# Retiming of the late x-sign/xw groups inside block 0: fewer early groups, a three-unit stride, and new offsets for the five stages

A Trainium2 kernel in raw Bass, reviewed for correctness before it was run.

## The reference

~~~python
import numpy as np
import jax
import jax.numpy as jnp
def _softmax(x, axis=-1):
    return jax.nn.softmax(x, axis=axis)
def _gelu(x):
    return jax.nn.gelu(x, approximate=True)
def _silu(x):
    return jax.nn.silu(x)
def _sigmoid(x):
    return jax.nn.sigmoid(x)
def _layernorm(x, axis=-1, eps=1e-05):
    m = jnp.mean(x, axis=axis, keepdims=True)
    v = jnp.var(x, axis=axis, keepdims=True)
    return (x - m) / jnp.sqrt(v + eps)
def _scatter_add(tgt, idx, src, axis=0):
    return tgt.at[idx].add(src)
def _segment_sum(src, seg, n):
    return jax.ops.segment_sum(src, seg, n)
kernel_name = 'mk_adj_resnorm_d1_adj_r2_64b2d9'
def setup_inputs(seed: int=0):
    np.random.seed(seed)
    _w = jnp.asarray
    def _rec_inputs():
        import jax
        import jax.numpy as jnp
        _gk = jax.random.key(seed)
        x = -0.0002928 + 1 * jax.random.normal(jax.random.fold_in(_gk, 1), (8192, 256), jnp.float32)
        _a = jax.random.bernoulli(jax.random.fold_in(_gk, 2), 0.000244141, (8192, 8192))
        _a = jnp.logical_or(_a, jnp.eye(8192, dtype=bool))
        _af = _a.astype(jnp.float32)
        _af = _af * jax.random.uniform(jax.random.fold_in(_gk, 3), (8192, 8192), jnp.float32, 0.05, 1)
        adj = _af
        return (x, adj)
    x, adj = _rec_inputs()
    def _L0_gnn_setup():
        import jax, jax.numpy as jnp
        import numpy as np
        def _bin_sign(v):
            return jnp.sign(v)
        def _bin_sign_z(v):
            return jnp.maximum(jnp.sign(v), 0.0)
        key = jax.random.key(seed)
        k1, k2, k3 = jax.random.split(key, 3)
        N, D_IN, D_OUT = (4096, 256, 256)
        x = jax.random.normal(k1, (N, D_IN), dtype=jnp.float32)
        support = jax.random.uniform(k2, (N, N), dtype=jnp.float32)
        weight = jax.random.normal(k3, (D_OUT, D_IN), dtype=jnp.float32)
        return {'x': x, 'support': support, 'weight': weight}
    _L0_gnn_all = _L0_gnn_setup()
    _L0_gnn_in = {k: v for k, v in _L0_gnn_all.items() if k in ('weight',)}
    del _L0_gnn_all
    return {'x': x, 'adj': adj, 'L0_gnn_weight': _L0_gnn_in['weight']}
def reference(x, adj, L0_gnn_weight):
    import jax
    import jax.numpy as jnp
    def _L0_gnn_ref(x, support, weight):
        import jax, jax.numpy as jnp
        import numpy as np
        def _bin_sign(v):
            return jnp.sign(v)
        def _bin_sign_z(v):
            return jnp.maximum(jnp.sign(v), 0.0)
        bw = _bin_sign(weight)
        ba = _bin_sign_z(x)
        xw = ba @ bw.T
        out = support @ xw
        return jax.nn.relu(out)
    x = _layernorm(x + _L0_gnn_ref(x, adj, L0_gnn_weight), axis=-1)
    return x
_drawn_inputs = setup_inputs
def setup_inputs(seed=0):
    import zlib
    import numpy as np
    out = dict(_drawn_inputs(seed))
    spreads = {}
    factors = {}
    for name, (base, spread) in spreads.items():
        noise = np.random.default_rng([zlib.crc32(name.encode()), seed]).standard_normal(out[name].shape)
        drawn = base * np.exp(spread * noise) if base else spread * noise
        out[name] = jnp.asarray(drawn.astype(out[name].dtype))
    for name, factor in factors.items():
        out[name] = (out[name] * factor).astype(out[name].dtype)
    return out
~~~

## The kernel before

This version deadlocked:

~~~text
DeadlockException: Deadlock detected!
simulate(): machine quiescent with 20 timeline(s) still parked — deadlock:
  core 0 I-111: parked on SemWait { wait: SyncWait { sync_type: semaphore, id: 143, ant_name: Some("units_turned"), wait_mode: sem_ge_imm, wait_value: Some(4), wait_reg: None }, receive_overhead_ns: 0 }
  core 0 I-1910: parked on SemWait { wait: SyncWait { sync_type: semaphore, id: 106, ant_name: Some("x_loaded5"), wait_mode: sem_ge_imm, wait_value: Some(64), wait_reg: None }, receive_overhead_ns: 11 }
  core 0 I-2822: parked on SemWait { wait: SyncWait { sync_type: semaphore, id: 137, ant_name: Some("steps_made"), wait_mode: sem_ge_imm, wait_value: Some(11), wait_reg: None }, receive_overhead_ns: 12 }
  core 0 I-478: parked on SemWait { wait: SyncWait { sync_type: semaphore, id: 144, ant_name: Some("his_made"), wait_mode: sem_ge_imm, wait_value: Some(3), wait_reg: None }, receive_overhead_ns: 35 }
  core 0 I-480: parked on DeviceAcquire { device: Engine { engine: Pool, component: WAIT_STAGE }, role: OTHER, parts: DeviceParts { mask: 65535, mode: 0 } }
  core 0 I-482: parked on DeviceAcquire { device: Engine { engine: Pool, component: WAIT_STAGE }, role: OTHER, parts: DeviceParts { mask: 65535, mode: 0 } }
  core 0 I-484: parked on DeviceAcquire { device: Engine { engine: Pool, component: WAIT_STAGE }, role: OTHER, parts: DeviceParts { mask: 65535, mode: 0 } }
[cut]
~~~

~~~python
import concourse.bass as bass
from concourse import mybir
from contextlib import ExitStack
P = 128
Q = 32
G = P // Q
BANK = 512
def build(nc, x, adj, w, out):
    f32, f32r, bf16 = mybir.dt.float32, mybir.dt.float32r, mybir.dt.bfloat16
    ALU = mybir.AluOpType
    ACT = mybir.ActivationFunctionType
    N, D = x.shape
    MB = BANK
    NT = MB // Q
    MT = MB // P
    NBLK = N // MB
    PAIRS = NBLK // 2
    DH = D // P
    SLOTS = 4
    CH = 8
    KC = N // CH
    KG = KC // G
    KB = KG // Q
    UK = 2
    UE = UK * MB
    UPC = KB // UK
    UB = CH * UPC
    UP = 2 * UB
    RING = 6
    V_UNITS = 10
    TP = 4
    EPS = 1e-5
    UPP = 2
    PARTS = UB // UPP
    XPARTS = 8
    XK = CH * KB // XPARTS
    GK = 4
    GROUPS = CH * KB // GK
    UPG = GK // UK
    EARLY = 10
    TURNED = UPP
    STEP_BUFS = 2
    def late(g, delay):
        return 4 * (g - EARLY) + delay
    STEP, TURN, COPY, XW, XW_COPY = 1, 1, 4, 4, 8
    assert all(late(g, XW_COPY) < g * UPG for g in range(EARLY, GROUPS))
    PIECES = [(NBLK - 1, range(0, MT // 2)), (NBLK, range(MT // 2, MT))]
    kinds = ["V" if n % UB * V_UNITS % UB < V_UNITS else "P" for n in range(UP)]
    per_pair = {k: kinds.count(k) for k in "PV"}
    assert per_pair["P"] % TP == 0 and "VV" not in "".join(kinds + kinds[:1])
    def known_met(value):
        return isinstance(value, int) and value <= 0
    def in_pair(n):
        return kinds[:n].count(kinds[n])
    def ordinal(q, n):
        return q * per_pair[kinds[n]] + in_pair(n)
    def ring_slot(n):
        s = n % RING
        return s, n - RING if n >= RING else max(m for m in range(UP) if m % RING == s) - UP
    adj_v = adj.rearrange("(q h t i) (c g k) -> q h c g i t k", h=2, t=NT, i=Q, c=CH, g=G)
    x_turn = x.rearrange("(c g b j) d -> c g j b d", c=CH, g=G, b=KB)
    x_rows = x.rearrange("(q h m p) d -> q h p m d", h=2, m=MT, p=P)
    out_rows = out.rearrange("(q h m p) d -> q h p m d", h=2, m=MT, p=P)
    w_rows = w.rearrange("(a p) i -> p a i", p=P)
    ctx = ExitStack()
    with ctx:
        def sb(name, shape, dt):
            return ctx.enter_context(nc.sbuf_tensor(name, shape, dt))
        def sem(name):
            return ctx.enter_context(nc.semaphore(name))
        with nc.sbuf_tensor("x_sb", [P, CH * KB, D], f32) as x_sb:
            pass
        xw = sb("xw", [P, CH * KB, D], f32r)
        raw = sb("raw", [P, SLOTS, NT * KG], f32)
        turned = sb("turned", [P, TP, UE], f32)
        hi = sb("hi", [P, RING, UE], f32r)
        lo = sb("lo", [P, RING, UE], f32r)
        rows = sb("rows", [P, MT, D], f32)
        relu = sb("relu", [P, DH, MB], f32)
        ident = sb("ident", [P, P], f32)
        ident_b = sb("ident_b", [P, P], bf16)
        stats = sb("stats", [P, MT, 6], f32)
        mv = sb("mv", [P, MT, 2], f32)
        std = sb("std", [P, MT], f32)
        rstd = sb("rstd", [P, MT], f32)
        shift = sb("shift", [P, MT], f32)
        eps = sb("eps", [P, 1], f32)
        flat = [t.rearrange("p a b -> p (a b)") for t in (relu[:], rows[:])]
        step_x = flat[0].bitcast(bf16).rearrange("p (s k d) -> p s k d", s=STEP_BUFS, k=GK)
        step_xT = flat[1].bitcast(bf16).rearrange("p (s k a n) -> p s k a n", s=2, k=GK, a=DH)
        w_sb, w_neg = (flat[1][:, i * DH * D:(i + 1) * DH * D].rearrange("p (a i) -> p a i", a=DH) for i in range(2))
        sign_w = sb("sign_w", [P, DH, D], bf16)
        sign_wT = sb("sign_wT", [P, DH, D], bf16)
        ps = ctx.enter_context(nc.psum_tensor("ps", [P, 8 * BANK], f32))
        acc = [[ps[:, (2 * h + a) * BANK:(2 * h + a + 1) * BANK] for a in range(DH)] for h in range(2)]
        back = ps[:, 6 * BANK:8 * BANK].rearrange("p (m d) -> p m d", m=MT)
        turned_v = ps[:, 4 * BANK:6 * BANK]
        ps_xw = [ps[:, 2 * b * BANK:2 * (b + 1) * BANK].rearrange("p (k d) -> p k d", k=GK) for b in range(2)]
        xw_buf = [g % 2 if g < EARLY else 1 for g in range(GROUPS)]
        ps_xT = [ps[:, b * BANK:(b + 1) * BANK].bitcast(bf16).rearrange("p (k a n) -> p k a n", k=GK, a=DH)
                 for b in (6, 7)]
        ps_wT = ps[:, 4 * BANK:5 * BANK].bitcast(bf16)[:, 0:DH * D].rearrange("p (a d) -> p a d", a=DH)
        w_loaded = sem("w_loaded")
        x_loaded = [sem(f"x_loaded{i}") for i in range(XPARTS)]
        parts_loaded = [sem(f"parts_loaded{i}") for i in range(PARTS)]
        adj_loaded = [sem(f"adj_loaded{s}") for s in range(SLOTS)]
        rows_loaded = sem("rows_loaded")
        rows_stored = sem("rows_stored")
        zeroed = sem("zeroed")
        idents_made = sem("idents_made")
        w_negs = sem("w_negs")
        signs_made = sem("signs_made")
        signs_turned = sem("signs_turned")
        signs_copied = sem("signs_copied")
        steps_made = sem("steps_made")
        steps_turned = sem("steps_turned")
        steps_copied = sem("steps_copied")
        late_steps_copied = sem("late_steps_copied")
        xw_made = sem("xw_made")
        xw_copied = sem("xw_copied")
        units_turned = sem("units_turned")
        his_made = sem("his_made")
        p_los_made = sem("p_los_made")
        v_los_made = sem("v_los_made")
        units_used = sem("units_used")
        first_halves = sem("first_halves")
        relus_made = sem("relus_made")
        relus_turned = sem("relus_turned")
        sums_made = sem("sums_made")
        stats_made = sem("stats_made")
        mvs_made = sem("mvs_made")
        stds_made = sem("stds_made")
        rstds_made = sem("rstds_made")
        shifts_made = sem("shifts_made")
        blocks_done = sem("blocks_done")
        last_piece_done = sem("last_piece_done")
        block = ctx.enter_context(nc.Block())
        LOWER, UPPER = range(0, G // 2), range(G // 2, G)
        IN_TURNS = [g for both in zip(LOWER, UPPER) for g in both]
        def start_chunk(eng, q, h, c, quadrants):
            dst = raw[:, c % SLOTS, :].rearrange("p (t k) -> p t k", t=NT)
            for g in quadrants:
                eng.dma_start(dst[g * Q:(g + 1) * Q], adj_v[q, h, c, g]).then_inc(adj_loaded[c % SLOTS], 16)
        @block.sync
        def _(sp):
            sp.dma_start(w_sb, w_rows).then_inc(w_loaded, 16)
            def load_x(i):
                c, k = i * XK // KB, i * XK % KB
                for g in IN_TURNS:
                    sp.dma_start(x_sb[g * Q:(g + 1) * Q, i * XK:(i + 1) * XK],
                                 x_turn[c, g, :, k:k + XK]).then_inc(x_loaded[i], 16)
            def load_part(i):
                c, u = i * UPP // UPC, i * UPP % UPC
                k0, k1 = u * UK * Q, (u + UPP) * UK * Q
                dst = raw[:, c % SLOTS, :].rearrange("p (t k) -> p t k", t=NT)
                if c >= SLOTS:
                    sp.wait_ge(units_turned, (c - SLOTS) * UPC + u + UPP)
                for g in IN_TURNS:
                    sp.dma_start(dst[g * Q:(g + 1) * Q, :, k0:k1],
                                 adj_v[0, 0, c, g, :, :, k0:k1]).then_inc(parts_loaded[i], 16)
            def load_chunk(q, h, c):
                n = (q * 2 + h) * CH + c
                sp.wait_ge(units_turned, (n - SLOTS + 1) * UPC)
                start_chunk(sp, q, h, c, LOWER)
            def block_before(q, h):
                return (q, 0) if h else (q - 1, 1)
            def store_rows(q, h):
                sp.wait_ge(blocks_done, q * 2 + h + 1)
                sp.dma_start(out_rows[q, h], rows[:]).then_inc(rows_stored, 16)
            def load_rows(q, h):
                b = q * 2 + h
                if known_met(b):
                    sp.wait_ge(xw_made, GROUPS)
                else:
                    sp.wait_ge(rows_stored, b * 16)
                sp.dma_start(rows[:], x_rows[q, h]).then_inc(rows_loaded, 16)
            def load_block_0():
                early = EARLY * GK // XK
                for i in range(early - 1):
                    load_x(i)
                for i in range(PARTS):
                    for j in range(early, XPARTS):
                        if late(j * XK // GK, STEP) == i * UPP:
                            load_x(j)
                    load_part(i)
                    if i == 0:
                        load_x(early - 1)
            def load_block(q, h):
                for c in range(CH):
                    load_chunk(q, h, c)
                    if c == 2 and not known_met(q * 2 + h - 1):
                        store_rows(*block_before(*block_before(q, h)))
                    if c == 3:
                        load_rows(*block_before(q, h))
            load_block_0()
            load_block(0, 1)
            with sp.Fori(1, PAIRS) as q:
                for h in range(2):
                    load_block(q, h)
            store_rows(PAIRS - 1, 0)
            load_rows(PAIRS - 1, 1)
            for b, ms in PIECES:
                if b == NBLK - 1:
                    sp.wait_ge(blocks_done, NBLK)
                else:
                    sp.wait_ge(last_piece_done, 1)
                sp.dma_start(out_rows[PAIRS - 1, 1, :, ms[0]:ms[-1] + 1],
                             rows[:, ms[0]:ms[-1] + 1]).then_inc(rows_stored, 16)
            sp.wait_ge(rows_stored, (NBLK - 1 + len(PIECES)) * 16)
        @block.gpsimd
        def _(pool):
            pool.memset(ident[:], 0.0).then_inc(zeroed, 1)
            pool.memset(ident_b[:], 0.0).then_inc(zeroed, 1)
            pool.memset(eps[:], EPS).then_inc(idents_made, 1)
            pool.wait_ge(zeroed, 2)
            for m in (ident, ident_b):
                pool.affine_select(out=m[:], in_=m[:], compare_op=ALU.not_equal, fill=1.0, base=0,
                                   pattern=[[-1, P]], channel_multiplier=1).then_inc(idents_made, 1)
            def pair(q):
                for n in range(UP):
                    if kinds[n] != "P":
                        continue
                    t = in_pair(n) % TP
                    s, _ = ring_slot(n)
                    pool.wait_ge(his_made, q * UP + n + 1)
                    pool.tensor_tensor(lo[:, s], turned[:, t], hi[:, s].bitcast(f32),
                                       ALU.subtract).then_inc(p_los_made, 1)
            pair(0)
            with pool.Fori(1, PAIRS) as q:
                pair(q)
        @block.scalar
        def _(act):
            def copy_late_step(n):
                act.wait_ge(steps_turned, n + 1)
                act.wait_ge(xw_made, n - 1)
                act.activation(step_xT[:, n % 2], ps_xT[n % 2], ACT.Copy).then_inc(late_steps_copied, 1)
            def copy_xw(n):
                act.wait_ge(xw_made, n + 1)
                act.activation(xw[:, n * GK:(n + 1) * GK], ps_xw[xw_buf[n]], ACT.Copy).then_inc(xw_copied, 1)
            def make_hi(q, n):
                s, prev = ring_slot(n)
                act.wait_ge(units_turned, q * UP + n + 1)
                if not known_met(q * UP + prev + 1):
                    act.wait_ge(units_used, q * UP + prev + 1)
                t = in_pair(n)
                src = turned[:, t % TP] if kinds[n] == "P" else turned_v
                act.activation(hi[:, s], src, ACT.Copy).then_inc(his_made, 1)
            def make_relu(q, h):
                b = q * 2 + h
                act.wait_ge(first_halves, b + 1)
                if not known_met(b):
                    act.wait_ge(relus_turned, b * MT)
                for a in range(DH):
                    if a == 1:
                        act.wait_ge(units_used, (b + 1) * UB)
                    act.activation(relu[:, a], acc[h][a], ACT.Relu).then_inc(relus_made, 1)
            def make_std(b, ms):
                act.wait_ge(mvs_made, b + 1)
                act.activation(std[:, ms], mv[:, ms, 1], ACT.Sqrt, bias=eps[:]).then_inc(stds_made, 1)
            def normalise(b, m, last):
                act.wait_ge(shifts_made, b + 1)
                done = act.activation(rows[:, m], rows[:, m], ACT.Identity,
                                      bias=shift[:, m:m + 1], scale=rstd[:, m:m + 1])
                if last:
                    done.then_inc(blocks_done, 1)
            def ending(q, h, u):
                if u == RING - 1:
                    make_relu(q, h)
                if u == 18:
                    make_std(q * 2 + h, slice(0, MT))
                if 22 <= u < 22 + MT:
                    normalise(q * 2 + h, u - 22, u - 22 == MT - 1)
            def load_chunk_after(q, n):
                later, c = divmod(n // UPC + SLOTS, 2 * CH)
                in_block_0 = known_met(q) and n // UPC + SLOTS < CH
                beyond_the_end = isinstance(q, int) and q + later >= PAIRS
                if n % UPC == UPC - 1 and not in_block_0 and not beyond_the_end:
                    start_chunk(act, q + later, c // CH, c % CH, UPPER)
            def pair(q):
                for n in range(UP):
                    if not (known_met(q) and n < TURNED):
                        make_hi(q, n)
                        load_chunk_after(q, n)
                    for g in range(EARLY, GROUPS):
                        if known_met(q) and n == late(g, COPY):
                            copy_late_step(g)
                        if known_met(q) and n == late(g, XW_COPY):
                            copy_xw(g)
                    if n < UB and not known_met(q):
                        ending(q - 1, 1, n)
                    if n >= UB:
                        ending(q, 0, n - UB)
            act.wait_ge(idents_made, 3)
            for g in range(EARLY - XK // GK):
                copy_xw(g)
            for n in range(TURNED):
                make_hi(0, n)
            for g in range(EARLY - XK // GK, EARLY):
                copy_xw(g)
            pair(0)
            with act.Fori(1, PAIRS - 1) as q:
                pair(q)
            pair(PAIRS - 1)
            make_relu(PAIRS - 1, 1)
            for b, ms in PIECES:
                make_std(b, slice(ms[0], ms[-1] + 1))
            b, ms = PIECES[0]
            for m in ms:
                normalise(b, m, m == ms[-1])
        @block.vector
        def _(dve):
            dve.wait_ge(w_loaded, 16)
            dve.tensor_scalar(w_neg, w_sb, 0.0, None, ALU.is_lt).then_inc(w_negs, 1)
            dve.wait_ge(w_negs, 1)
            dve.scalar_tensor_tensor(out=sign_w[:], in0=w_sb, scalar=0.0, in1=w_neg,
                                     op0=ALU.is_gt, op1=ALU.subtract).then_inc(signs_made, 1)
            def make_step(n):
                dve.wait_ge(x_loaded[n * GK // XK], G * 16)
                if n >= STEP_BUFS:
                    dve.wait_ge(steps_turned, n - STEP_BUFS + 1)
                dve.tensor_scalar(step_x[:, n % STEP_BUFS], x_sb[:, n * GK:(n + 1) * GK], 0.0, None,
                                  ALU.is_gt).then_inc(steps_made, 1)
            def copy_step(n):
                dve.wait_ge(steps_turned, n + 1)
                if n >= 2:
                    dve.wait_ge(xw_made, n - 1)
                dve.tensor_copy(step_xT[:, n % 2], ps_xT[n % 2]).then_inc(steps_copied, 1)
            dve.wait_ge(signs_turned, 1)
            dve.tensor_copy(sign_wT[:], ps_wT).then_inc(signs_copied, 1)
            def turn(q, n):
                h, c, u = n // UB, n % UB // UPC, n % UPC
                s = c % SLOTS
                if known_met(q) and n < UB:
                    if n % UPP == 0:
                        dve.wait_ge(parts_loaded[n // UPP], G * 16)
                elif u == 0:
                    dve.wait_ge(adj_loaded[s], ((q * 2 + h - 1) * (CH // SLOTS) + c // SLOTS + 1) * G * 16)
                t = in_pair(n)
                if known_met(q) and n == 0:
                    dve.wait_ge(signs_copied, 1)
                if kinds[n] == "P":
                    dst = turned[:, t % TP]
                    if not known_met(ordinal(q, n) - TP + 1):
                        dve.wait_ge(p_los_made, ordinal(q, n) - TP + 1)
                else:
                    dst = turned_v
                    if not known_met(ordinal(q, n)):
                        dve.wait_ge(v_los_made, ordinal(q, n))
                src = raw[:, c % SLOTS, :].rearrange("p (t k j) -> p k t j", t=NT, j=Q)[:, u * UK:(u + 1) * UK]
                dve.transpose(dst.rearrange("p (k t j) -> p k t j", k=UK, j=Q), src).then_inc(units_turned, 1)
            def make_lo(q, n):
                s, _ = ring_slot(n)
                dve.wait_ge(his_made, q * UP + n + 1)
                dve.tensor_tensor(lo[:, s], turned_v[:, :],
                                  hi[:, s].bitcast(f32), ALU.subtract).then_inc(v_los_made, 1)
            def add_rows(ms):
                dve.tensor_tensor(rows[:, ms], back[:, ms], rows[:, ms], ALU.add).then_inc(sums_made, 1)
            def make_stats(b, m):
                dve.wait_ge(sums_made, b + 1)
                dve.bn_stats(stats[:, m], rows[:, m]).then_inc(stats_made, 1)
            def make_mv(m):
                return dve.bn_aggr(mv[:, m], stats[:, m])
            def make_rstd(b, ms):
                dve.wait_ge(stds_made, b + 1)
                dve.reciprocal(rstd[:, ms], std[:, ms]).then_inc(rstds_made, 1)
            def make_shift(b, ms):
                dve.wait_ge(rstds_made, b + 1)
                dve.scalar_tensor_tensor(out=shift[:, ms], in0=mv[:, ms, 0], scalar=-1.0, in1=rstd[:, ms],
                                         op0=ALU.mult, op1=ALU.mult).then_inc(shifts_made, 1)
            def ending(q, h, u):
                b, whole = q * 2 + h, slice(0, MT)
                if u == 13:
                    dve.wait_ge(relus_turned, (b + 1) * MT)
                    dve.wait_ge(rows_loaded, (b + 1) * 16)
                    add_rows(whole)
                if u == 14:
                    for m in range(MT):
                        make_stats(b, m)
                if u == 15:
                    dve.wait_ge(stats_made, (b + 1) * MT)
                if u == 16:
                    for m in range(MT):
                        last = make_mv(m)
                    last.then_inc(mvs_made, 1)
                if u == 20:
                    make_rstd(b, whole)
                if u == 21:
                    make_shift(b, whole)
            def pair(q):
                for n in range(UP):
                    for g in range(EARLY, GROUPS):
                        if known_met(q) and n == late(g, STEP):
                            make_step(g)
                    if not (known_met(q) and n < TURNED):
                        turn(q, n)
                    if n and kinds[n - 1] == "V" and not (known_met(q) and n < TURNED):
                        make_lo(q, n - 1)
                    if n < UB and not known_met(q):
                        ending(q - 1, 1, n)
                    if n >= UB:
                        ending(q, 0, n - UB)
            make_step(0)
            for g in range(1, EARLY):
                if g == EARLY - XK // GK:
                    copy_step(g - 1)
                    for n in range(TURNED):
                        turn(0, n)
                    for n in range(TURNED - 1):
                        if kinds[n] == "V":
                            make_lo(0, n)
                make_step(g)
                if g != EARLY - XK // GK:
                    copy_step(g - 1)
            copy_step(EARLY - 1)
            assert kinds[-1] == "P"
            pair(0)
            with dve.Fori(1, PAIRS) as q:
                pair(q)
            dve.wait_ge(rows_loaded, NBLK * 16)
            for b, ms in PIECES:
                dve.wait_ge(relus_turned, (NBLK - 1) * MT + ms[-1] + 1)
                add_rows(slice(ms[0], ms[-1] + 1))
                for m in ms:
                    make_stats(b, m)
                dve.wait_ge(stats_made, (NBLK - 1) * MT + ms[-1] + 1)
                for m in ms:
                    last = make_mv(m)
                last.then_inc(mvs_made, 1)
            b, ms = PIECES[0]
            make_rstd(b, slice(ms[0], ms[-1] + 1))
            make_shift(b, slice(ms[0], ms[-1] + 1))
            b, ms = PIECES[1]
            make_rstd(b, slice(ms[0], ms[-1] + 1))
            dve.wait_ge(rstds_made, b + 1)
            for m in ms:
                last = dve.tensor_scalar(rows[:, m], rows[:, m], mv[:, m, 0:1], rstd[:, m:m + 1],
                                         ALU.subtract, ALU.mult)
            last.then_inc(last_piece_done, 1)
        @block.tensor
        def _(pe):
            pe.wait_ge(idents_made, 3)
            pe.wait_ge(signs_made, 1)
            for a in range(DH):
                for i in range(DH):
                    last = pe.transpose(ps_wT[:, i, a * P:(a + 1) * P], sign_w[:, a, i * P:(i + 1) * P], ident_b[:])
            last.then_inc(signs_turned, 1)
            def wait_step_copied(n):
                if n < EARLY:
                    pe.wait_ge(steps_copied, n + 1)
                else:
                    pe.wait_ge(late_steps_copied, n + 1 - EARLY)
            def turn_step(n):
                pe.wait_ge(steps_made, n + 1)
                if n >= 2:
                    wait_step_copied(n - 2)
                for k in range(GK):
                    for i in range(DH):
                        last = pe.transpose(ps_xT[n % 2][:, k, i], step_x[:, n % STEP_BUFS, k, i * P:(i + 1) * P],
                                            ident_b[:])
                last.then_inc(steps_turned, 1)
            def make_xw(n):
                wait_step_copied(n)
                if n >= 2:
                    pe.wait_ge(xw_copied, max(m for m in range(n) if xw_buf[m] == xw_buf[n]) + 1)
                for k in range(GK):
                    for i in range(DH):
                        last = pe.matmul(ps_xw[xw_buf[n]][:, k], step_xT[:, n % 2, k, i], sign_wT[:, i],
                                         start=(i == 0), stop=(i == DH - 1))
                last.then_inc(xw_made, 1)
            turn_step(0)
            pe.wait_ge(signs_copied, 1)
            for g in range(1, EARLY):
                if g == EARLY - XK // GK:
                    make_xw(g - 1)
                turn_step(g)
                if g != EARLY - XK // GK:
                    make_xw(g - 1)
            make_xw(EARLY - 1)
            def use_unit(q, n):
                h, u = n // UB, n % UB
                s, _ = ring_slot(n)
                if known_met(q) and n == 0:
                    pe.wait_ge(xw_copied, EARLY)
                if known_met(q) and n < UB and n % UPG == 0 and n // UPG >= EARLY:
                    pe.wait_ge(xw_copied, n // UPG + 1)
                if u == 0 and not known_met(q):
                    pe.wait_ge(relus_made, ((q - 1) * 2 + h + 1) * DH)
                pe.wait_ge(p_los_made if kinds[n] == "P" else v_los_made, ordinal(q, n) + 1)
                def product(k, a, part):
                    step = u * UK + k
                    return pe.matmul(acc[h][a], xw[:, step, a * P:(a + 1) * P], part[:, s, k * MB:(k + 1) * MB],
                                     start=(step == 0 and part is hi), stop=(step == CH * KB - 1 and part is lo))
                if u == UB - 1:
                    for a in range(DH):
                        for k in range(UK):
                            for part in (hi, lo):
                                last = product(k, a, part)
                        if a == 0:
                            last.then_inc(first_halves, 1)
                else:
                    for k in range(UK):
                        for a in range(DH):
                            for part in (hi, lo):
                                last = product(k, a, part)
                last.then_inc(units_used, 1)
            def turn_back(q, h):
                if not known_met(q * 2 + h):
                    pe.wait_ge(sums_made, q * 2 + h)
                for a in range(DH):
                    pe.wait_ge(relus_made, (q * 2 + h) * DH + a + 1)
                    for m in range(MT):
                        last = pe.transpose(back[:, m, a * P:(a + 1) * P], relu[:, a, m * P:(m + 1) * P],
                                            ident[:])
                        if a == DH - 1:
                            last.then_inc(relus_turned, 1)
            BACK_AT = 4
            def pair(q):
                for n in range(UP):
                    for g in range(EARLY, GROUPS):
                        if known_met(q) and n == late(g, TURN):
                            turn_step(g)
                        if known_met(q) and n == late(g, XW):
                            make_xw(g)
                    use_unit(q, n)
                    if n == BACK_AT and not known_met(q):
                        turn_back(q - 1, 1)
                    if n == UB + BACK_AT:
                        turn_back(q, 0)
            pair(0)
            with pe.Fori(1, PAIRS) as q:
                pair(q)
            turn_back(PAIRS - 1, 1)
_INS = ['x', 'adj', 'L0_gnn_weight']
_OUTS = [((8192, 256), 'float32')]
def kernel(**inputs):
    import numpy as _np
    import concourse.bacc as _bacc
    from concourse import mybir as _mybir
    from concourse.bass_utils import run_bass_kernel_spmd as _run
    nc = _bacc.Bacc("TRN2", target_bir_lowering=False, num_devices=1)
    arrays, args = {}, []
    for name in _INS:
        a = _np.ascontiguousarray(inputs[name])
        arrays[f"in_{name}_dram"] = a
        args.append(nc.dram_tensor(f"in_{name}_dram", a.shape, _mybir.dt.from_np(a.dtype), kind="ExternalInput").ap())
    for i, (shape, dtype) in enumerate(_OUTS):
        dt = _mybir.dt.from_np(_np.dtype(dtype))
        args.append(nc.dram_tensor(f"out_{i}_dram", shape, dt, kind="ExternalOutput").ap())
    build(nc, *args)
    r = _run(nc, [arrays], core_ids=[0])
    got = tuple(r.results[0][f"out_{i}_dram"] for i in range(len(_OUTS)))
    return got[0]
~~~

## The change

The kernel computes relu(adj @ (step(x) @ sign(w).T)) with adj split into hi and lo float32r parts, then adds x and normalises each row. Only the first 8 of the 16 xw groups are now made before the product starts. The other 8 are threaded through block 0 every three units, with step, turn, copy, matmul and copy-out placed at fixed unit offsets. The step offset becomes 0, so that each late x load falls on an even unit index, where the load loop looks for it.

~~~diff
--- before.py
+++ after.py
@@ -36,14 +36,14 @@
     XK = CH * KB // XPARTS
     GK = 4
     GROUPS = CH * KB // GK
     UPG = GK // UK
-    EARLY = 10
+    EARLY = 8
     TURNED = UPP
     STEP_BUFS = 2
     def late(g, delay):
-        return 4 * (g - EARLY) + delay
-    STEP, TURN, COPY, XW, XW_COPY = 1, 1, 4, 4, 8
+        return 3 * (g - EARLY) + delay
+    STEP, TURN, COPY, XW, XW_COPY = 0, 1, 3, 2, 6
     assert all(late(g, XW_COPY) < g * UPG for g in range(EARLY, GROUPS))
     PIECES = [(NBLK - 1, range(0, MT // 2)), (NBLK, range(MT // 2, MT))]
     kinds = ["V" if n % UB * V_UNITS % UB < V_UNITS else "P" for n in range(UP)]
     per_pair = {k: kinds.count(k) for k in "PV"}
~~~

## The check

The check is the build for the chip, then a run in the instruction-level simulator with its race detector on. The run must end, and the outputs must be finite and agree with the reference within bounds. The ways it can end:

A. it passes
B. a data race: two accesses to the same memory (SBUF, PSUM or DRAM) that nothing orders, a PSUM bank conflict among them
C. a semaphore race: a wait that different increments can meet, or an increment or clear that is not ordered with a wait and can change what the wait sees
D. deadlock or hang: instructions wait on each other for ever, whether the build finds the cycle, the simulator stops, or the run times out
E. NaN or inf turns up in an output or on the way
F. wrong values: finite, but they differ from the reference by more than the check allows
G. a read of memory that was never written or still holds another tile's data, or an access out of bounds
H. the build refuses the kernel: no space, an operand or instruction that the hardware rules do not allow, or a check of the builder such as low-precision accumulation
I. the chip stops the program with an error

## The review, before the run

Constants: UP=64, UB=32, GROUPS=16, UPG=2, EARLY=8, XK=8, GK=4. For late group g=8+j the stages sit at these units:
- DVE step: 3j.
- PE turn: 3j+1.
- PE xw: 3j+2.
- ACT copy: 3j+3.
- ACT xw copy: 3j+6.

The assertion holds; its tightest case is g=15, 27 < 30.

**The old deadlock.** `load_x(j)` is issued only if `late(j * XK // GK, STEP) == i * UPP`. The old left side was 8j-39, always odd, so x_loaded5 never rose. It is now 6j-24, giving 0, 6, 12, 18 for j=4..7, which match i=0, 3, 6, 9. `early` is 4, so parts 0..2 go first and part 3 follows `load_part(0)`. All eight are issued. The only SP wait ahead of part 7 is `load_part(8)`, needing units_turned 2, which the prologue supplies.

**Prologue, split at g=6.** DVE does copy_step(5), two turns, then make_lo(0), which waits on make_hi(0). ACT reaches make_hi(0) after copy_xw(5). PE makes xw(5) before turn_step(6). There is no cycle.

**Cycles in pair(0).** The doubtful spot is PE at 3j+2 waiting for an ACT copy placed later, at 3j+3.
- That copy follows make_hi(3j+3), which needs units_used 3j-2; PE has already finished 3j+2 units.
- It needs units_turned 3j+4, so DVE passes make_step(9+j). That wants steps_turned 8+j, given by PE at 3j-2.
- The copy itself wants steps_turned 9+j, from PE at 3j+1, and xw_made 7+j.
- ACT first runs copy_xw(7+j), which needs xw_made 8+j, from PE at 3j-1.
- The turn waits on p_los_made for a unit at least five back.
- make_xw(9+j) at 3j+5 needs xw_copied 9+j, from ACT at 3j+6. That needs units_used 3j+1.

Every edge points backwards.

**xw before use.** U(0) waits xw_copied 8. Even units from 16 wait n//2+1. U(30) waits 16; ACT delivers it at unit 27, needing units_used 22.

**Banks.**
- Late groups use `ps_xw[1]`, banks 2 and 3, while block 0 accumulates in 0 and 1. `xw_buf` gives make_xw(8) predecessor 7, so it waits xw_copied 8.
- acc[1] starts at U(32), after the xw_copied 16 wait at U(30).
- ps_xT uses banks 6 and 7. turn_step(g) waits for copy g-2, switching from steps_copied to late_steps_copied at EARLY.
- `back` takes banks 6 and 7 at unit 36, after make_xw(15) waited for all eight late copies.
- turned_v owns banks 4 and 5 after signs_copied.
- By the Trainium skill's PSUM page a start clears bits over its whole bank. The two k regions in one xw bank are made one after the other, so no open group is harmed.

**Shared SBUF.**
- xw takes over x_sb's bytes. copy_xw(g) writes only group g, after DMA, step, turn and matmul of g in one semaphore chain.
- step_x shares relu. make_step waits steps_turned g-1, and the first relu follows first_halves from U(31).
- step_xT shares rows. Copies wait xw_made g-1, and the DVE-to-ACT handover at g=8 is ordered by xw_made 7. The first row load waits `sp.wait_ge(xw_made, GROUPS)`.

**Semaphores.** steps_copied is raised only by DVE; late_steps_copied and xw_copied only by ACT. x_loaded and parts_loaded each receive exactly 64. adj_loaded rounds are gated by units_turned, so increments of two rounds cannot mix.

**Ring, later pairs and tail.** These are untouched. For hi/lo slots, make_hi waits for the previous user in units_used. At the end, blocks_done reaches 16 and rows_stored reaches 17×16. mvs_made, stds_made and rstds_made each reach 17, as the two pieces require.

**Shapes, space, numerics.** No tensor changed and SBUF stays near 203 KiB. The steps are 0 or 1 and the signs are integers, so the retiming changes no arithmetic.

**Least trust.** The late copy/xw handshake between ACT and PE deserves least, because ACT's offset lies beyond PE's. Next is everything after unit 2, which the earlier run never executed.

Chances: A 86%, B 4%, C 1%, D 4%, E 1%, F 2%, G 1%, H 1%, I 0%.
Forecast: A.

## The result

The version passed the check.

## Why

**What the earlier run decides.** In the failed version `late(j * XK // GK, STEP)` was 8j-39. It is odd for every j, while `i * UPP` is even, so `load_x(5)`, `load_x(6)` and `load_x(7)` were never issued.

In DVE's code `make_step(10)` stood at unit 1, before the turn of unit 2, and waited on `x_loaded5`. In SP's code no `load_x(5)` was ever emitted, so nothing could raise that semaphore. The report agrees with this:
- `x_loaded5` is waited for at 64.
- PE's `turn_step(10)` waits for `steps_made` 11.
- Pool waits for `his_made` 3, that is unit 2.
- `units_turned` 4 is the wait of SP's `load_part(9)`, because DVE had made only the two turns of its prologue.

**Why the loads now come.** With stride 3, `EARLY = 8` and `STEP` 0 the left side is 6j-24, so 0, 6, 12 and 18 for j = 4 to 7. These match parts 0, 3, 6 and 9. Parts 0 to 3 of x come from the first loop and from `load_x(early - 1)`. Ahead of `load_x(7)` SP's only wait is in `load_part(8)`, for `units_turned` 2, which DVE's prologue supplies. With `STEP` left at 1 the left side would be 6j-23, odd again, and the same kind of hang would follow (not run).

**PE and ACT in the late groups.** Take group 8+j for j from 1 to 6; at j = 0 the group before belongs to the prologue, and at j = 7 there is no `make_step(16)`. PE's `make_xw` stands at unit 3j+2, ahead of that unit's product. ACT's `copy_late_step`, for which it waits, stands at unit 3j+3, after `make_hi(3j+3)`.
- That `make_hi` needs `units_used` 3j-2 (for j ≥ 1, the slot's previous user in the ring of 6). PE has finished 3j+2 units by then.
- It needs `units_turned` 3j+4, so DVE must pass `make_step(9+j)`. That waits for the turn PE made at unit 3j-2.
- ACT first runs `copy_xw(7+j)`, whose matmul PE issued at unit 3j-1.

Each of these leads back to work that PE has already done. In general `make_hi` at unit 3j+COPY needs `units_used` 3j+COPY-5, against the 3j+XW that PE has done. With XW 2, a COPY of 8 would break this bound. With XW_COPY 6 a COPY of 7 would already close a circle, because ACT's `copy_xw(8+j)` at unit 3j+6 would then stand before the copy that the same group's matmul waits for (neither was run).

**The xw bank.** Late groups all use banks 2 and 3, because `xw_buf` gives 1 from `EARLY` on, while block 0 accumulates in banks 0 and 1. Group 8 waits for `xw_copied` 8 and each later group for its predecessor's copy. Plain `g % 2` throughout would have put group 8 over the open sums of block 0 (not run).

**xw before use.** `pe.wait_ge(xw_copied, n // UPG + 1)` guards each even unit from 16. The last group is copied at ACT's unit 27 and first used at unit 30. Bank group 2 and 3 goes to `acc[1]` only at unit 32, after that wait.

**The handover from DVE to ACT at group 8.** `step_xT` slot 0 was last read by `make_xw(6)`, and `act.wait_ge(xw_made, n - 1)` asks for 7. PE's `wait_step_copied` changes from `steps_copied` to `late_steps_copied` at `EARLY`, so each counter has one engine raising it.

**What stays open.** The runs do not separate the changed numbers. With the old `EARLY` and stride, a `STEP` of 0 would give 8j-40, which matches parts 0, 4 and 8. Whether that version would pass was not run. No timing is shown, so nothing says whether the new spacing is faster.

## On a chip

The simulator pass shows one timing of the engines and no speed. On a chip the order rests on the semaphore waits in the code, traced above. The Trainium skill's page "PSUM — Partial Sum Buffer" says a matmul whose start clears another open group's bits gives wrong numbers and no error, so a chip run would still need its outputs compared with the reference.

## The review in hindsight

The review was right, and two steps decided it. The first was solving the load loop's match as numbers: 8j-39 "always odd" before, 6j-24 giving 0, 6, 12 and 18 after. That explained the earlier hang and showed all eight x parts being issued. The second was the place that looked backwards, "PE at 3j+2 waiting for an ACT copy placed later, at 3j+3". It was not accepted or condemned by its look. The waits ahead of that copy were traced, those on PE to work PE has already done and the turn's to a unit at least five back.

The ring claim, `units_used` 3j-2 against 3j+2, leaves a margin of four units, which the review did not state as a general bound on COPY against XW. That is a matter of form. The 4% kept for a hang was fair, since the earlier run had stopped before almost all of this schedule.

## What to carry to other kernels

When a load is emitted only if a computed slot equals a loop index, list the values on both sides for every item: a parity mismatch drops the load silently, and the wait on it hangs, as the earlier run shows. When the offsets of a schedule across engines are moved, write each wait as a unit number and check that what the other engine must pass first lies at or before units already finished, with the depth of the ring counted in. A wait on something placed at a later index is not by itself a cycle.
